# A change to a kernel

A Trainium2 kernel in Tile. Each change is traced through the code before it is run; then its result is given, and at the end why.

## The inputs

The reference program's inputs, by name, type and shape:

~~~text
x: float32 [32, 8, 256, 256]
L0_conv_K_local: float32 [8, 1, 3, 3]
L0_conv_Wp: float32 [128, 8, 3, 3]
L0_conv_bp: float32 [128]
L0_conv_Wu: float32 [8, 128, 1, 1]
L0_conv_bu: float32 [8]
L0_conv_Wg1: float32 [8, 24, 3, 3]
L0_conv_bg1: float32 [8]
L0_conv_Wg2: float32 [8, 8, 1, 1]
L0_conv_bg2: float32 [8]
L1_conv_weight: float32 [8, 8, 3, 3]
L1_conv_bias: float32 [8]
L2_conv_weight: float32 [8, 8, 3, 3]
L2_conv_bias: float32 [8]
L3_conv_weight: float32 [1, 1, 5, 5]
~~~

## The kernel

This version passes the check below.

~~~python
from contextlib import ExitStack
import numpy as np
import concourse.bass as bass
import concourse.tile as tile
from concourse import mybir
from concourse._compat import with_exitstack
F32 = mybir.dt.float32
BF16 = mybir.dt.bfloat16
AF = mybir.ActivationFunctionType
ALU = mybir.AluOpType
AX = mybir.AxisListType
PSUM = bass.MemoryType.PSUM
DRAM = bass.MemoryType.DRAM
P = 128
C = 8
H = W = 256
HB = 16
RB = H // HB
HP, WP = H + 2, W + 2
NPX = RB * W
NCH = NPX // 512
PW = 8
TY, TX = H // RB, W // PW
SY = TY + 1
SN = (TX + 2) * SY + 1
AT = SY + 1
RN = TX * SY - 1
RINGS = (
    (0, 16, PW - 1, PW, -SY, 1, 0),
    (16, 16, 0, PW, SY, 1, 0),
    (32, 8, (RB - 1) * PW, 1, -1 - SY, 3, SY),
    (56, 8, 0, 1, 1 - SY, 3, SY),
)
RING = 80
STEPS = 15
R_, EPS_, BETA_ = 3.9, 0.3, 0.15
FLOOR = -1.0e12
ROUND = 12582912.0
MAX_Q = 127.0
def window(ap, offset, dims):
    return bass.AP(ap.tensor, ap.offset + offset, [list(d) for d in dims])
@with_exitstack
def kernel_body(
    ctx, tc, x, patch, ring, wp, bp, wu, bu, wg1, wga, wgb, bg1, wg2, bg2, w1, b1, w2, b2, w3,
    w3h, eye, gavg, gavr, gsel, out,
):
    nc = tc.nc
    B = x.shape[0]
    keep = ctx.enter_context(tc.tile_pool(name="keep", bufs=1))
    dram = ctx.enter_context(tc.tile_pool(name="dram", bufs=1, space=DRAM))
    small = ctx.enter_context(tc.tile_pool(name="small", bufs=4))
    def const(pool, src, shape, name):
        t = pool.tile(shape, F32, name=name)
        nc.sync.dma_start(t, src)
        return t
    gavg_sb = const(keep, gavg, [P, P], "gavg_sb")
    gavr_sb = const(keep, gavr, [P, P], "gavr_sb")
    gsel_sb = const(keep, gsel, [P, 4], "gsel_sb")
    eye_sb = const(keep, eye, [P, P], "eye_sb")
    ones = keep.tile([P, P], F32, name="ones")
    nc.vector.memset(ones, 1.0)
    stat1 = keep.tile([P, B, 2], F32, name="stat1")
    peak1 = keep.tile([P, B], F32, name="peak1")
    x1_d = [dram.tile([P, NPX], F32, name=f"x1_d{b}") for b in range(B)]
    x3_d = [dram.tile([P, NPX], F32, name=f"x3_d{b}") for b in range(2)]
    def group_stats(psum, bn, dst, avg):
        mv = small.tile([P, 2], F32, name="mv")
        nc.vector.bn_aggr(mv, bn.rearrange("p a b -> p (a b)"))
        ps = psum.tile([P, 512], F32, name="ps")
        nc.tensor.matmul(ps[:, 0:1], avg, mv[:, 0:1], start=True, stop=True)
        nc.vector.tensor_copy(dst[:, 0:1], ps[:, 0:1])
        t = small.tile([P, 4], F32, name="t")
        nc.vector.tensor_tensor(t[:, 0:1], mv[:, 0:1], dst[:, 0:1], ALU.subtract)
        nc.vector.tensor_tensor(t[:, 1:2], t[:, 0:1], t[:, 0:1], ALU.mult)
        nc.vector.tensor_tensor(t[:, 1:2], t[:, 1:2], mv[:, 1:2], ALU.add)
        ps2 = psum.tile([P, 512], F32, name="ps2", tag="ps")
        nc.tensor.matmul(ps2[:, 0:1], avg, t[:, 1:2], start=True, stop=True)
        u = small.tile([P, 4], F32, name="u")
        nc.vector.tensor_scalar(u[:, 0:1], ps2[:, 0:1], 1e-5, None, ALU.add)
        nc.scalar.activation(u[:, 1:2], u[:, 0:1], AF.Sqrt)
        nc.vector.reciprocal(u[:, 2:3], u[:, 1:2])
        nc.vector.tensor_tensor(u[:, 2:3], u[:, 2:3], u[:, 0:1], ALU.mult)
        nc.vector.tensor_tensor(u[:, 3:4], u[:, 2:3], u[:, 1:2], ALU.add)
        nc.vector.tensor_scalar(u[:, 3:4], u[:, 3:4], 0.5, None, ALU.mult)
        nc.vector.reciprocal(dst[:, 1:2], u[:, 3:4])
    def by_group(psum, st):
        sel = small.tile([P, 4, 2], F32, name="sel")
        for j in range(2):
            nc.vector.tensor_scalar(sel[:, :, j], gsel_sb, st[:, j : j + 1], None, ALU.mult)
        ps = psum.tile([P, 512], F32, name="ps")
        nc.tensor.matmul(ps[:, 0:8], ones, sel.rearrange("p a b -> p (a b)"), start=True, stop=True)
        got = small.tile([P, 4, 2], F32, name="got")
        nc.vector.tensor_copy(got.rearrange("p a b -> p (a b)"), ps[:, 0:8])
        return got
    def beside(queue, t, src, q):
        row, long = HB * WP, (HB - 1) * WP - 2
        for i, (p, to, at) in enumerate(((P - C, 1, 0), (0, 0, 1))):
            queue.dma_start(
                t[q + 24 * i : q + 24 * i + 24, :, :].rearrange("p k w -> p (k w)")[
                    :, to * WP : to * WP + long
                ],
                window(src, p * row + at * WP, [[row, C], [1, 3], [1, long]]),
            )
    def top(psum, t, name):
        m = small.tile([P, 1], F32, name=f"m_{name}")
        nc.vector.tensor_reduce(m, t, AX.X, ALU.max, apply_absolute_value=True)
        ps = psum.tile([P, 512], F32, name="ps")
        nc.tensor.matmul(ps[0:1, 0:P], m, eye_sb, start=True, stop=True)
        g = small.tile([1, 1], F32, name=f"g_{name}")
        nc.vector.tensor_reduce(g, ps[0:1, 0:P], AX.X, ALU.max)
        ps2 = psum.tile([P, 512], F32, name="ps2", tag="ps")
        nc.tensor.matmul(ps2[:, 0:1], ones[0:1, :], g, start=True, stop=True)
        got = keep.tile([P, 1], F32, name=f"top_{name}")
        nc.vector.tensor_copy(got, ps2[:, 0:1])
        return got
    with ExitStack() as es:
        wt = es.enter_context(tc.tile_pool(name="wt0", bufs=1))
        dp = es.enter_context(tc.tile_pool(name="drive", bufs=1))
        imp = es.enter_context(tc.tile_pool(name="im", bufs=2))
        qp = es.enter_context(tc.tile_pool(name="quarters", bufs=2))
        hp = es.enter_context(tc.tile_pool(name="h", bufs=3))
        ps_c = es.enter_context(tc.tile_pool(name="ps_c", bufs=3, space=PSUM))
        ps_n = es.enter_context(tc.tile_pool(name="ps_n", bufs=2, space=PSUM))
        psum = es.enter_context(tc.tile_pool(name="ps_a", bufs=3, space=PSUM))
        patch_sb = const(wt, patch, [P, C, P], "patch_sb")
        ring_sb = const(wt, ring, [RING, C, P], "ring_sb")
        wp_sb = const(wt, wp, [72, P], "wp_sb")
        bp_sb = const(wt, bp, [P, 1], "bp_sb")
        wu_sb = const(wt, wu, [P, 4, 32], "wu_sb")
        bu_sb = const(wt, bu, [P, 1], "bu_sb")
        wg1_sb = const(wt, wg1, [P, 3, 3, P], "wg1_sb")
        wga_sb = const(wt, wga, [96, P], "wga_sb")
        wgb_sb = const(wt, wgb, [72, P], "wgb_sb")
        bg1_sb = const(wt, bg1, [P, 1], "bg1_sb")
        wg2_sb = const(wt, wg2, [P, P], "wg2_sb")
        bg2_sb = const(wt, bg2, [P, 1], "bg2_sb")
        for t in (patch_sb, ring_sb):
            flat = t.rearrange("p c m -> p (c m)")
            nc.vector.tensor_scalar(flat, flat, -R_ * (1.0 - BETA_) * EPS_, None, ALU.mult)
        for c in range(C):
            nc.vector.scalar_tensor_tensor(
                patch_sb[:, c, :], eye_sb, -R_ * (1.0 - BETA_) * (1.0 - EPS_), patch_sb[:, c, :],
                ALU.mult, ALU.add,
            )
        xb = wt.tile([P, RB, WP], F32, name="xb")
        nh = wt.tile([P, HB + 2, WP], F32, name="nh")
        zero = wt.tile([C, WP], F32, name="zero")
        hbs = [wt.tile([72, 2, WP], F32, name=f"hb{i}") for i in range(2)]
        states = [wt.tile([P, 4, SN], F32, name=f"state{i}") for i in range(2)]
        rings = [wt.tile([RING, 4, SN], F32, name=f"rings{i}") for i in range(2)]
        for t in (xb, nh, zero, *hbs, *states, *rings):
            nc.gpsimd.memset(t, 0.0)
        xn_d = [dram.tile([C, HP, WP], F32, name=f"xn_d{i}") for i in range(3)]
        xr_d = [dram.tile([P, HB, W], F32, name=f"xr_d{i}") for i in range(3)]
        nr_d = [dram.tile([P, HB, WP], F32, name=f"nr_d{i}") for i in range(3)]
        cr_d = [dram.tile([P, HB, WP], F32, name=f"cr_d{i}") for i in range(3)]
        for t in xn_d:
            nc.sync.dma_start(
                window(t, 0, [[HP * WP, C], [(HP - 1) * WP, 2], [1, WP]]),
                nh[0:C, 0:2, :],
            )
        def inner(c):
            return states[c // 4][:, c % 4, AT : AT + TX * SY].rearrange("p (x y) -> p x y", y=SY)[:, :, 0:TY]
        def spread(half):
            long = 3 * SN + RN
            state = states[half]
            row = state.ap[0][0]
            to = rings[half].rearrange("p c n -> p (c n)")
            for q, n, p, step, far, m, by in RINGS:
                at = p * row + AT + far
                dims = [[step * row, n]] + ([[by, m]] if m > 1 else []) + [[1, long]]
                nc.sync.dma_start(to[q : q + n * m, 0:long], window(state, at, dims))
        def on_rows(t, width):
            return window(t, 0, [[width, P], [C * HB * width, RB], [1, width]])
        def lattice(b):
            xi = xb[:, :, 1 : 1 + W]
            nc.sync.dma_start(xi, x[b].rearrange("c (k r) w -> (c k) r w", k=HB))
            nc.sync.dma_start(
                on_rows(xr_d[b % 3], W), x[b].rearrange("c (k r) w -> (c k) r w", k=HB)
            )
            yield 6
            bn = small.tile([P, RB, 6], F32, name="bn0")
            for r in range(RB):
                nc.vector.bn_stats(bn[:, r, :], xb[:, r, 1 : 1 + W])
            st = small.tile([P, 2], F32, name="st")
            group_stats(psum, bn, st, gavg_sb)
            yield 2
            flat = dp.tile([P, NPX], F32, name="dr")
            nc.vector.tensor_scalar(
                flat.rearrange("p (x r w) -> p r x w", x=TX, r=RB),
                xi.rearrange("p r (x w) -> p r x w", w=PW),
                st[:, 0:1], st[:, 1:2], ALU.subtract, ALU.mult,
            )
            nc.vector.tensor_scalar(xi, xi, st[:, 0:1], st[:, 1:2], ALU.subtract, ALU.mult)
            nc.sync.dma_start(
                window(xn_d[b % 3], WP, [[HP * WP, C], [RB * WP, HB], [1, RB * WP]]),
                xb.rearrange("p r w -> p (r w)"),
            )
            nc.sync.dma_start(on_rows(nr_d[b % 3], WP), xb)
            yield 3
            for t4 in range(TX // 4):
                ps = psum.tile([P, 512], F32, name="ps")
                for j in range(4):
                    nc.tensor.transpose(
                        ps[:, bass.ts(j, P)], flat[:, bass.ts(4 * t4 + j, P)], eye_sb
                    )
                nc.scalar.copy(flat[:, bass.ts(t4, 512)], ps)
                if t4 % 4 == 3:
                    yield 0.5
            dr = flat.rearrange("p (x c y) -> p c x y", x=TX, c=C)
            for c in range(C):
                v = inner(c)
                nc.vector.scalar_tensor_tensor(
                    v, dr[:, c], 1.0, dr[:, c], ALU.subtract, ALU.mult
                )
                if c % 4 == 3:
                    spread(c // 4)
            nc.scalar.mul(flat, flat, BETA_)
            yield 1.5
            for step in range(STEPS):
                for half in range(2):
                    for c in range(4 * half, 4 * half + 4):
                        ps = ps_c.tile([P, 512], F32, name="psc")
                        o = ps.rearrange("p (x y) -> p x y", y=TY)
                        v = inner(c)
                        nc.tensor.matmul(o, patch_sb[:, c, :], v, start=True, stop=False)
                        nc.tensor.matmul(
                            o, ring_sb[:, c, :],
                            rings[half][:, c % 4, 0 : TX * SY].rearrange(
                                "p (x y) -> p x y", y=SY
                            )[:, :, 0:TY],
                            start=False, stop=True,
                        )
                        nc.vector.scalar_tensor_tensor(v, o, FLOOR, dr[:, c], ALU.max, ALU.add)
                        if step < STEPS - 1:
                            nc.vector.scalar_tensor_tensor(v, v, 1.0, v, ALU.subtract, ALU.mult)
                        else:
                            nc.vector.tensor_scalar(
                                dr[:, c], v, 0.0001, 1.0 - 0.0001, ALU.max, ALU.min
                            )
                    if step < STEPS - 1:
                        spread(half)
                    yield 1
            for t4 in range(TX // 4):
                ps = psum.tile([P, 512], F32, name="ps")
                for j in range(4):
                    nc.tensor.transpose(
                        ps[:, bass.ts(j, P)], flat[:, bass.ts(4 * t4 + j, P)], eye_sb
                    )
                nc.vector.tensor_copy(
                    xb[:, :, 1 + 32 * t4 : 33 + 32 * t4].rearrange("p r (x w) -> p r x w", w=PW),
                    ps.rearrange("p (x r w) -> p r x w", x=4, r=RB),
                )
                if t4 % 4 == 3:
                    yield 0.5
            nc.sync.dma_start(on_rows(cr_d[b % 3], WP), xb)
        LATTICE = 11 + 1 + 1.5 + 2 * STEPS + 1
        def beside_blocks(t, src, q, k0, n, pad):
            row = (HB + 2 * pad) * WP
            for i, (p, k) in enumerate(((P - C, k0 - 1), (0, k0 + 1))):
                to = t[q + 24 * i : q + 24 * i + 24, :, :].rearrange("p k w -> p (k w)")
                a, z = max(k, -pad), min(k + n, HB + pad)
                for at, m, source, row_, start in (
                    (a - k, z - a, src, row, p * row + (a + pad) * WP),
                    (0, a - k, zero, WP, 0),
                    (z - k, k + n - z, zero, WP, 0),
                ):
                    if m > 0:
                        long = m * WP - 2
                        nc.scalar.dma_start(
                            to[:, at * WP : at * WP + long],
                            window(source, start, [[row_, C], [1, 3], [1, long]]),
                        )
        def gated(b):
            xn, xr, nr, cr = xn_d[b % 3], xr_d[b % 3], nr_d[b % 3], cr_d[b % 3]
            bn = small.tile([P, NCH, 6], F32, name="bn")
            ext = small.tile([P, 2, NCH], F32, name="ext")
            run = 8 * WP - 2
            def hidden(r2):
                pn = ps_n.tile([P, 512], F32, name="pn")
                late = []
                def second():
                    for hh, r in late:
                        q, i = divmod(r, 4)
                        nc.tensor.matmul(
                            pn[32 * q : 32 * q + 32, :], wu_sb[:, i, :], hh,
                            start=i == 0, stop=i == 3,
                        )
                    late.clear()
                for half in range(2):
                    im = imp.tile([72, 2, 8 * WP], F32, name="im")
                    for dy in range(3):
                        for k in range(2):
                            at = ((2 * r2 + k) * RB + 8 * half + dy) * WP
                            nc.gpsimd.dma_start(
                                im[24 * dy : 24 * dy + 24, k, 0:run],
                                window(xn, at, [[HP * WP, C], [1, 3], [1, run]]),
                            )
                    for rows in ((0, 4, 1, 5), (2, 6, 3, 7)):
                        four = []
                        for i, j in enumerate(rows):
                            ph = psum.tile([P, 512], F32, name="ph", tag="ps")
                            nc.tensor.matmul(
                                ph.rearrange("p (k w) -> p k w", w=W), wp_sb,
                                im[:, :, j * WP : j * WP + W], start=True, stop=True,
                            )
                            hh = hp.tile([P, 512], F32, name="hh", bufs=6)
                            nc.scalar.activation(hh, ph, AF.Relu, bias=bp_sb)
                            four.append((hh, 8 * half + j))
                            if i == 1:
                                second()
                            yield
                        late += four
                second()
                nc.scalar.activation(
                    nh[:, 1 + 2 * r2 : 3 + 2 * r2, 1 : 1 + W],
                    pn.rearrange("p (k w) -> p k w", w=W), AF.Sigmoid, bias=bu_sb,
                )
                if r2 > 0:
                    beside_blocks(hbs[(r2 - 1) % 2], nh, 0, 2 * r2 - 2, 2, 1)
                if r2 == NCH - 1:
                    beside_blocks(hbs[r2 % 2], nh, 0, 2 * r2, 2, 1)
            quarter = {}
            def gate(r2):
                k0 = 2 * r2
                if r2 % 2 == 0:
                    for name, t in (("xq", nr), ("cq", cr)):
                        quarter[name] = qp.tile([P, 4, WP], F32, name=name)
                        nc.scalar.dma_start(quarter[name], t[:, k0 : k0 + 4, :])
                    quarter["ha"] = qp.tile([96, 4, WP], F32, name="ha")
                    for q, t in ((0, nr), (48, cr)):
                        beside_blocks(quarter["ha"], t, q, k0, 4, 0)
                xc = hp.tile([P, 2, W], F32, name="xc", bufs=2)
                nc.scalar.dma_start(xc, xr[:, k0 : k0 + 2, :])
                xq, cq, ha = (
                    quarter[n][:, 2 * (r2 % 2) : 2 * (r2 % 2) + 2, :] for n in ("xq", "cq", "ha")
                )
                pg = ps_n.tile([P, 512], F32, name="pg", tag="pn")
                o = pg.rearrange("p (k w) -> p k w", w=W)
                for s, src in enumerate((xq, cq, nh[:, k0 + 1 : k0 + 3, :])):
                    for dx in range(3):
                        nc.tensor.matmul(
                            o, wg1_sb[:, s, dx, :], src[:, :, dx : dx + W],
                            start=s == dx == 0, stop=False,
                        )
                    yield
                nc.tensor.matmul(o, wga_sb, ha[:, :, 0:W], start=False, stop=False)
                nc.tensor.matmul(o, wgb_sb, hbs[r2 % 2][:, :, 0:W], start=False, stop=True)
                g1 = hp.tile([P, 512], F32, name="g1", tag="gt", bufs=2)
                nc.scalar.activation(g1, pg, AF.Relu, bias=bg1_sb)
                yield
                pq = psum.tile([P, 512], F32, name="pq", tag="ps")
                nc.tensor.matmul(pq, wg2_sb, g1, start=True, stop=True)
                gt = hp.tile([P, 2, W], F32, name="gt", tag="gt", bufs=2)
                nc.scalar.activation(gt.rearrange("p r w -> p (r w)"), pq, AF.Sigmoid, bias=bg2_sb)
                ci = cq[:, :, 1 : 1 + W]
                ni = nh[:, k0 + 1 : k0 + 3, 1 : 1 + W]
                df = hp.tile([P, 2, W], F32, name="df", bufs=1)
                nc.vector.tensor_tensor(df, ci, ni, ALU.subtract)
                nc.vector.tensor_tensor(gt, gt, df, ALU.mult)
                nc.vector.tensor_tensor(gt, gt, ni, ALU.add)
                nc.vector.tensor_tensor(xc, xc, gt, ALU.add)
                flat = xc.rearrange("p k w -> p (k w)")
                nc.vector.bn_stats(bn[:, r2, :], flat)
                nc.vector.tensor_reduce(ext[:, 0, r2 : r2 + 1], flat, AX.X, ALU.max)
                nc.vector.tensor_reduce(ext[:, 1, r2 : r2 + 1], flat, AX.X, ALU.min)
                nc.gpsimd.dma_start(x1_d[b][:, bass.ts(r2, 512)], flat)
                yield
            gates = (None for r2 in range(NCH) for _ in gate(r2))
            for r2 in range(NCH):
                for i, _ in enumerate(hidden(r2)):
                    yield
                    if r2 > 1 and i % 3 == 2:
                        next(gates)
                        yield
            for _ in gates:
                yield
            st = stat1[:, b, :]
            group_stats(psum, bn, st, gavr_sb)
            ext2 = small.tile([P, 2], F32, name="ext2")
            nc.vector.tensor_reduce(ext2[:, 0:1], ext[:, 0, :], AX.X, ALU.max)
            nc.vector.tensor_reduce(ext2[:, 1:2], ext[:, 1, :], AX.X, ALU.min)
            nc.vector.tensor_scalar(ext2, ext2, st[:, 0:1], st[:, 1:2], ALU.subtract, ALU.mult)
            nc.vector.tensor_reduce(peak1[:, b : b + 1], ext2, AX.X, ALU.max, apply_absolute_value=True)
        GATED = NCH * (RB + 5)
        done = 0
        rest = (None for b in range(B) for _ in gated(b))
        for b in range(B):
            at = 0
            for load in lattice(b):
                at += load
                due = ((b - 1.25) * LATTICE + at) * GATED / LATTICE
                while done < due:
                    next(rest)
                    done += 1
        for _ in rest:
            pass
    with ExitStack() as es:
        wt = es.enter_context(tc.tile_pool(name="wt1", bufs=1))
        two = es.enter_context(tc.tile_pool(name="two", bufs=2))
        psum = es.enter_context(tc.tile_pool(name="ps_b", bufs=3, space=PSUM))
        ps_v = es.enter_context(tc.tile_pool(name="ps_v", bufs=5, space=PSUM))
        w1_sb = const(wt, w1, [P, 4, P], "w1_sb")
        b1_sb = const(wt, b1, [P, 1], "b1_sb")
        w2_sb = const(wt, w2, [P, 4, P], "w2_sb")
        b2_sb = const(wt, b2, [P, 1], "b2_sb")
        w3_sb = const(wt, w3, [P, 5, P], "w3_sb")
        w3h_sb = const(wt, w3h, [72, 2, P], "w3h_sb")
        w1f = w1_sb.rearrange("p a b -> p (a b)")
        sc = wt.tile([P, 4], F32, name="sc")
        for j, m in ((0, top(psum, peak1, "x")), (1, top(psum, w1f, "w"))):
            nc.vector.reciprocal(sc[:, j : j + 1], m)
            nc.vector.tensor_scalar(sc[:, j : j + 1], sc[:, j : j + 1], MAX_Q, None, ALU.mult)
        nc.vector.tensor_tensor(sc[:, 2:3], sc[:, 0:1], sc[:, 1:2], ALU.mult)
        nc.vector.reciprocal(sc[:, 3:4], sc[:, 2:3])
        def quantize(dst, t, s):
            nc.vector.tensor_scalar(t, t, s, MAX_Q, ALU.mult, ALU.min)
            nc.vector.tensor_scalar(t, t, -MAX_Q, ROUND, ALU.max, ALU.add)
            nc.scalar.activation(dst, t, AF.Copy, bias=-ROUND)
        w1_bf = wt.tile([P, 4, P], BF16, name="w1_bf")
        quantize(w1_bf.rearrange("p a b -> p (a b)"), w1f, sc[:, 1:2])
        qh = wt.tile([P, HB, WP], BF16, name="qh")
        qb = wt.tile([72, HB, WP], BF16, name="qb")
        xh = wt.tile([P, HB, WP], F32, name="xh")
        xb2 = wt.tile([72, HB, WP], F32, name="xb2")
        xr = wt.tile([P, 2, C, W + 4], F32, name="xr")
        xr2 = wt.tile([72, C, W + 4], F32, name="xr2")
        for t in (qh, qb, xh, xb2, xr, xr2):
            nc.gpsimd.memset(t, 0.0)
        def conv3(src, near, w, i):
            ps = ps_v.tile([P, 512], F32, name="psv")
            o = ps.rearrange("p (k w) -> p k w", w=W)
            for dx in range(3):
                nc.tensor.matmul(
                    o, w[:, dx, :], src[:, 2 * i : 2 * i + 2, dx : dx + W],
                    start=dx == 0, stop=False,
                )
            nc.tensor.matmul(
                o, w[0:72, 3, :], near[:, 2 * i : 2 * i + 2, 0:W], start=False, stop=True
            )
            return ps
        def layer1(b):
            x1 = two.tile([P, NPX], F32, name="x1")
            nc.gpsimd.dma_start(x1, x1_d[b])
            for k in range(4):
                t = two.tile([P, 1024], F32, name="tq")
                nc.vector.tensor_scalar(
                    t, x1[:, bass.ts(k, 1024)], stat1[:, b, 0:1], stat1[:, b, 1:2],
                    ALU.subtract, ALU.mult,
                )
                quantize(
                    qh[:, 4 * k : 4 * k + 4, 1 : 1 + W],
                    t.rearrange("p (r w) -> p r w", w=W), sc[:, 0:1],
                )
            beside(nc.sync, qb, qh, 0)
            x2 = two.tile([P, NPX], F32, name="x2")
            bn = small.tile([P, NCH, 6], F32, name="bn")
            for i in range(NCH):
                ps = conv3(qh, qb, w1_bf, i)
                c = x2[:, bass.ts(i, 512)]
                nc.scalar.activation(c, ps, AF.Identity, bias=b1_sb, scale=sc[:, 3:4])
                nc.vector.tensor_tensor(c, c, x1[:, bass.ts(i, 512)], ALU.add)
                nc.vector.bn_stats(bn[:, i, :], c)
            st = small.tile([P, 2], F32, name="st2")
            group_stats(psum, bn, st, gavr_sb)
            return x2, st
        def layer2(b, x2, st):
            nc.vector.tensor_scalar(
                xh[:, :, 1 : 1 + W], x2.rearrange("p (k w) -> p k w", w=W),
                st[:, 0:1], st[:, 1:2], ALU.subtract, ALU.mult,
            )
            beside(nc.sync, xb2, xh, 0)
            bn = small.tile([P, NCH, 6], F32, name="bn")
            for i in range(NCH):
                ps = conv3(xh, xb2, w2_sb, i)
                c = x2[:, bass.ts(i, 512)]
                nc.vector.scalar_tensor_tensor(c, ps, b2_sb, c, ALU.add, ALU.add)
                nc.vector.bn_stats(bn[:, i, :], c)
            x3 = x3_d[b % 2]
            nc.gpsimd.dma_start(x3, x2)
            st3 = small.tile([P, 2], F32, name="st3")
            group_stats(psum, bn, st3, gavr_sb)
            gs = by_group(psum, st3)
            y = two.tile([P, 2, C, W], F32, name="y")
            for k in range(HB):
                nc.gpsimd.dma_start(
                    y[RB * (k % 8) : RB * (k % 8) + RB, k // 8, :, :],
                    window(x3, k * W, [[C * NPX, RB], [NPX, C], [1, W]]),
                )
            return y, gs
        def layer3(b, y, gs):
            for g in range(4):
                for k in range(2):
                    nc.vector.tensor_scalar(
                        xr[:, k, 2 * g : 2 * g + 2, 2 : 2 + W], y[:, k, 2 * g : 2 * g + 2, :],
                        gs[:, g, 0:1], gs[:, g, 1:2], ALU.subtract, ALU.mult,
                    )
            wide = C * (W + 4)
            for k, p, other in ((0, 0, 1), (1, P - 2, 0)):
                nc.sync.dma_start(
                    xr2[10 * k : 10 * k + 10].rearrange("p c w -> p (c w)")[:, 0 : wide - 4],
                    window(xr, (2 * p + other) * wide, [[2 * wide, 2], [1, 5], [1, wide - 4]]),
                )
            for g in range(4):
                for k in range(2):
                    ps = ps_v.tile([P, 512], F32, name="psv")
                    o = ps.rearrange("p (c w) -> p c w", w=W)
                    for dx in range(5):
                        nc.tensor.matmul(
                            o, w3_sb[:, dx, :], xr[:, k, 2 * g : 2 * g + 2, dx : dx + W],
                            start=dx == 0, stop=False,
                        )
                    nc.tensor.matmul(
                        o, w3h_sb[:, k, :], xr2[:, 2 * g : 2 * g + 2, 0:W],
                        start=False, stop=True,
                    )
                    c = y[:, k, 2 * g : 2 * g + 2, :]
                    nc.vector.tensor_tensor(c, o, c, ALU.add)
            for k in range(2):
                nc.sync.dma_start(
                    out[b, :, k * P : (k + 1) * P, :].rearrange("c p w -> p c w"), y[:, k, :, :]
                )
        twos, threes = {}, {}
        for b in range(B + 3):
            if b >= 3:
                layer3(b - 3, *threes.pop(b - 3))
            if 1 <= b <= B:
                threes[b - 1] = layer2(b - 1, *twos.pop(b - 1))
            if b < B:
                twos[b] = layer1(b)
def laid_out(inputs):
    f = np.float32
    K = inputs["L0_conv_K_local"]
    rows = np.arange(P)
    w3 = np.zeros((P, 5, P), f)
    w3h = np.zeros((72, 2, P), f)
    k5 = inputs["L3_conv_weight"][0, 0]
    patch = np.zeros((P, C, P), f)
    ring = np.zeros((RING, C, P), f)
    for m in rows:
        for dy in range(3):
            for dx in range(3):
                y, x = m // PW + dy - 1, m % PW + dx - 1
                far = (-SY if x < 0 else SY if x >= PW else 0) + (-1 if y < 0 else y >= RB)
                p = y % RB * PW + x % PW
                if far == 0:
                    patch[p, :, m] = K[:, 0, dy, dx]
                for q, n, p0, step, far0, count, by in RINGS:
                    for j in range(count):
                        i, off = divmod(p - p0, step)
                        if far0 + j * by == far and off == 0 and 0 <= i < n:
                            ring[q + i * count + j, :, m] = K[:, 0, dy, dx]
    for dy in range(5):
        for m in rows:
            k = m + dy - 2
            if k < 0:
                w3h[10 + 5 * (k + 2) : 15 + 5 * (k + 2), 1, m] = k5[dy]
            elif k >= P:
                w3h[5 * (k - P) : 5 * (k - P) + 5, 0, m] = k5[dy]
            else:
                w3[k, :, m] = k5[dy]
    def on_rows(w):
        o, i = w.shape[:2]
        a = np.zeros((RB, i, 3, RB, o), f)
        for r in range(RB):
            for dy in range(3):
                if 0 <= r + dy - 1 < RB:
                    a[r + dy - 1, :, :, r, :] = w[:, :, dy, :].transpose(1, 2, 0)
        return a.reshape(RB * i, 3, RB * o)
    def beside(w):
        o, i = w.shape[:2]
        a = np.zeros((2, i, 3, RB, o), f)
        a[0, :, :, 0, :] = w[:, :, 0, :].transpose(1, 2, 0)
        a[1, :, :, RB - 1, :] = w[:, :, 2, :].transpose(1, 2, 0)
        return a.reshape(6 * i, RB * o)
    def whole(w):
        a = np.zeros((P, 4, P), f)
        a[:, 0:3] = on_rows(w)
        a[0 : 6 * w.shape[1], 3] = beside(w)
        return a
    def per_row(v):
        return np.tile(v, RB)[:, None]
    Wg1 = inputs["L0_conv_Wg1"]
    parts = [Wg1[:, C * s : C * s + C] for s in range(3)]
    wgb = np.zeros((72, P), f)
    wgb[0:48] = beside(parts[2])
    wu = np.zeros((P, 4, 4, C), f)
    for r in range(4):
        wu[:, r, r] = inputs["L0_conv_Wu"][:, :, 0, 0].T
    wg2 = np.zeros((RB, C, RB, C), f)
    for r in range(RB):
        wg2[r, :, r, :] = inputs["L0_conv_Wg2"][:, :, 0, 0].T
    pair = np.arange(P) % C // 2
    gavr = (pair[:, None] == pair).astype(f) / f(32)
    gavg = np.zeros((P, P), f)
    gsel = np.zeros((P, 4), f)
    for g in range(4):
        gavg[32 * g : 32 * g + 32, 32 * g : 32 * g + 32] = 1 / 32
        gsel[2 * g, g] = 1
    arrays = dict(
        x=inputs["x"],
        patch=patch,
        ring=ring,
        wp=inputs["L0_conv_Wp"].transpose(2, 1, 3, 0).reshape(72, P),
        bp=inputs["L0_conv_bp"][:, None],
        wu=wu.reshape(P, 4, 4 * C),
        bu=per_row(inputs["L0_conv_bu"]),
        wg1=np.stack([on_rows(w) for w in parts], 1),
        wga=np.concatenate([beside(w) for w in parts[:2]]),
        wgb=wgb,
        bg1=per_row(inputs["L0_conv_bg1"]),
        wg2=wg2.reshape(P, P),
        bg2=per_row(inputs["L0_conv_bg2"]),
        w1=whole(inputs["L1_conv_weight"]),
        b1=per_row(inputs["L1_conv_bias"]),
        w2=whole(inputs["L2_conv_weight"]),
        b2=per_row(inputs["L2_conv_bias"]),
        w3=w3,
        w3h=w3h,
        eye=np.eye(P, dtype=f),
        gavg=gavg,
        gavr=gavr,
        gsel=gsel,
    )
    return {k: np.ascontiguousarray(v) for k, v in arrays.items()}
def program(arrays):
    import concourse.bacc as bacc
    nc = bacc.Bacc("TRN2", target_bir_lowering=False, num_devices=1)
    args = {
        name: nc.dram_tensor(f"in_{name}", a.shape, F32, kind="ExternalInput").ap()
        for name, a in arrays.items()
    }
    out = nc.dram_tensor("out", arrays["x"].shape, F32, kind="ExternalOutput").ap()
    with tile.TileContext(nc) as tc:
        kernel_body(tc, **args, out=out)
    return nc
def kernel(**inputs):
    from concourse.bass_utils import run_bass_kernel_spmd
    arrays = laid_out({k: np.asarray(v) for k, v in inputs.items()})
    nc = program(arrays)
    r = run_bass_kernel_spmd(nc, [{f"in_{k}": a for k, a in arrays.items()}], core_ids=[0])
    return r.results[0]["out"]
~~~

## The check

Each version is built for the chip and then run in the instruction-level simulator with its race detector on. The run must end, and the outputs must be finite and agree with the reference within bounds. A version can fail by a data race, a semaphore race, a deadlock, NaN or inf, wrong values, a read of memory that it has not written, or a refusal by the build. The simulator fills memory that was never written with NaN and refuses most reads of bytes that still belong to an earlier tile. Tile gives a tile its slot at its first write; tiles of one tag take their slots in the order in which the code first writes them, while other ready work may be reordered; a deadlock over slots is found when the kernel is built.

## Change 1, to the kernel above

~~~diff
--- before.py
+++ after.py
@@ -32,6 +32,9 @@
     (56, 8, 0, 1, 1 - SY, 3, SY),
 )
 RING = 80
+CP = 6
+HALF = CP // 2
+RQ = 4
 STEPS = 15
 R_, EPS_, BETA_ = 3.9, 0.3, 0.15
 FLOOR = -1.0e12
@@ -41,7 +44,7 @@
     return bass.AP(ap.tensor, ap.offset + offset, [list(d) for d in dims])
 @with_exitstack
 def kernel_body(
-    ctx, tc, x, patch, ring, wp, bp, wu, bu, wg1, wga, wgb, bg1, wg2, bg2, w1, b1, w2, b2, w3,
+    ctx, tc, x, patch, ring, taps, pick, wp, bp, wu, bu, wg1, wga, wgb, bg1, wg2, bg2, w1, b1, w2, b2, w3,
     w3h, eye, gavg, gavr, gsel, out,
 ):
     nc = tc.nc
@@ -122,8 +125,10 @@
         ps_c = es.enter_context(tc.tile_pool(name="ps_c", bufs=3, space=PSUM))
         ps_n = es.enter_context(tc.tile_pool(name="ps_n", bufs=2, space=PSUM))
         psum = es.enter_context(tc.tile_pool(name="ps_a", bufs=3, space=PSUM))
-        patch_sb = const(wt, patch, [P, C, P], "patch_sb")
-        ring_sb = const(wt, ring, [RING, C, P], "ring_sb")
+        patch_sb = const(wt, patch, [P, CP, P], "patch_sb")
+        ring_sb = const(wt, ring, [RING, CP, P], "ring_sb")
+        taps_sb = const(wt, taps, [P, 9], "taps_sb")
+        pick_sb = const(wt, pick, [P, P], "pick_sb")
         wp_sb = const(wt, wp, [72, P], "wp_sb")
         bp_sb = const(wt, bp, [P, 1], "bp_sb")
         wu_sb = const(wt, wu, [P, 4, 32], "wu_sb")
@@ -137,7 +142,11 @@
         for t in (patch_sb, ring_sb):
             flat = t.rearrange("p c m -> p (c m)")
             nc.vector.tensor_scalar(flat, flat, -R_ * (1.0 - BETA_) * EPS_, None, ALU.mult)
-        for c in range(C):
+        nc.vector.tensor_scalar(taps_sb, taps_sb, -R_ * (1.0 - BETA_) * EPS_, None, ALU.mult)
+        nc.vector.tensor_scalar(
+            taps_sb[:, 4:5], taps_sb[:, 4:5], -R_ * (1.0 - BETA_) * (1.0 - EPS_), None, ALU.add
+        )
+        for c in range(CP):
             nc.vector.scalar_tensor_tensor(
                 patch_sb[:, c, :], eye_sb, -R_ * (1.0 - BETA_) * (1.0 - EPS_), patch_sb[:, c, :],
                 ALU.mult, ALU.add,
@@ -146,9 +155,10 @@
         nh = wt.tile([P, HB + 2, WP], F32, name="nh")
         zero = wt.tile([C, WP], F32, name="zero")
         hbs = [wt.tile([72, 2, WP], F32, name=f"hb{i}") for i in range(2)]
-        states = [wt.tile([P, 4, SN], F32, name=f"state{i}") for i in range(2)]
-        rings = [wt.tile([RING, 4, SN], F32, name=f"rings{i}") for i in range(2)]
-        for t in (xb, nh, zero, *hbs, *states, *rings):
+        states = [wt.tile([P, HALF, SN], F32, name=f"state{i}") for i in range(2)]
+        rings = [wt.tile([RING, HALF, SN], F32, name=f"rings{i}") for i in range(2)]
+        strip = wt.tile([P, RQ + 2, WP], F32, name="strip")
+        for t in (xb, nh, zero, *hbs, *states, *rings, strip):
             nc.gpsimd.memset(t, 0.0)
         xn_d = [dram.tile([C, HP, WP], F32, name=f"xn_d{i}") for i in range(3)]
         xr_d = [dram.tile([P, HB, W], F32, name=f"xr_d{i}") for i in range(3)]
@@ -160,9 +170,9 @@
                 nh[0:C, 0:2, :],
             )
         def inner(c):
-            return states[c // 4][:, c % 4, AT : AT + TX * SY].rearrange("p (x y) -> p x y", y=SY)[:, :, 0:TY]
+            return states[c // HALF][:, c % HALF, AT : AT + TX * SY].rearrange("p (x y) -> p x y", y=SY)[:, :, 0:TY]
         def spread(half):
-            long = 3 * SN + RN
+            long = (HALF - 1) * SN + RN
             state = states[half]
             row = state.ap[0][0]
             to = rings[half].rearrange("p c n -> p (c n)")
@@ -172,9 +182,25 @@
                 nc.sync.dma_start(to[q : q + n * m, 0:long], window(state, at, dims))
         def on_rows(t, width):
             return window(t, 0, [[width, P], [C * HB * width, RB], [1, width]])
+        def edges():
+            nc.sync.dma_start(strip[2:P, 0, 1 : 1 + W], strip[0 : P - 2, RQ, 1 : 1 + W])
+            nc.sync.dma_start(strip[0 : P - 2, RQ + 1, 1 : 1 + W], strip[2:P, 1, 1 : 1 + W])
         def lattice(b):
             xi = xb[:, :, 1 : 1 + W]
             nc.sync.dma_start(xi, x[b].rearrange("c (k r) w -> (c k) r w", k=HB))
+            d2 = dp.tile([P, RQ, W], F32, name="d2")
+            acc = dp.tile([P, RQ, W], F32, name="acc")
+            nc.sync.dma_start(
+                d2.rearrange("p r w -> p (r w)"),
+                window(x, (b * C + CP) * H * W, [[RQ * W, H // RQ], [H * W, 2], [1, RQ * W]]),
+            )
+            own = strip[:, 1 : 1 + RQ, 1 : 1 + W]
+            def tap(dy, dx):
+                nc.vector.scalar_tensor_tensor(
+                    acc, strip[:, dy : dy + RQ, dx : dx + W],
+                    taps_sb[:, 3 * dy + dx : 3 * dy + dx + 1],
+                    d2 if dy == 1 and dx == 0 else acc, ALU.mult, ALU.add,
+                )
             nc.sync.dma_start(
                 on_rows(xr_d[b % 3], W), x[b].rearrange("c (k r) w -> (c k) r w", k=HB)
             )
@@ -197,6 +223,14 @@
                 xb.rearrange("p r w -> p (r w)"),
             )
             nc.sync.dma_start(on_rows(nr_d[b % 3], WP), xb)
+            ps = psum.tile([P, 512], F32, name="ps")
+            nc.tensor.matmul(ps[:, 0:2], pick_sb, st, start=True, stop=True)
+            st2 = small.tile([P, 2], F32, name="st2")
+            nc.vector.tensor_copy(st2, ps[:, 0:2])
+            nc.vector.tensor_scalar(d2, d2, st2[:, 0:1], st2[:, 1:2], ALU.subtract, ALU.mult)
+            nc.vector.scalar_tensor_tensor(own, d2, 1.0, d2, ALU.subtract, ALU.mult)
+            nc.scalar.mul(d2, d2, BETA_)
+            edges()
             yield 3
             for t4 in range(TX // 4):
                 ps = psum.tile([P, 512], F32, name="ps")
@@ -208,25 +242,27 @@
                 if t4 % 4 == 3:
                     yield 0.5
             dr = flat.rearrange("p (x c y) -> p c x y", x=TX, c=C)
-            for c in range(C):
+            for c in range(CP):
                 v = inner(c)
                 nc.vector.scalar_tensor_tensor(
                     v, dr[:, c], 1.0, dr[:, c], ALU.subtract, ALU.mult
                 )
-                if c % 4 == 3:
-                    spread(c // 4)
+                if c % HALF == HALF - 1:
+                    spread(c // HALF)
             nc.scalar.mul(flat, flat, BETA_)
             yield 1.5
+            for dx in range(3):
+                tap(1, dx)
             for step in range(STEPS):
                 for half in range(2):
-                    for c in range(4 * half, 4 * half + 4):
+                    for c in range(HALF * half, HALF * half + HALF):
                         ps = ps_c.tile([P, 512], F32, name="psc")
                         o = ps.rearrange("p (x y) -> p x y", y=TY)
                         v = inner(c)
                         nc.tensor.matmul(o, patch_sb[:, c, :], v, start=True, stop=False)
                         nc.tensor.matmul(
                             o, ring_sb[:, c, :],
-                            rings[half][:, c % 4, 0 : TX * SY].rearrange(
+                            rings[half][:, c % HALF, 0 : TX * SY].rearrange(
                                 "p (x y) -> p x y", y=SY
                             )[:, :, 0:TY],
                             start=False, stop=True,
@@ -240,6 +276,20 @@
                             )
                     if step < STEPS - 1:
                         spread(half)
+                    if half == 0:
+                        for dy in (0, 2):
+                            for dx in range(3):
+                                tap(dy, dx)
+                        if step < STEPS - 1:
+                            nc.vector.scalar_tensor_tensor(own, acc, 1.0, acc, ALU.subtract, ALU.mult)
+                            edges()
+                        else:
+                            nc.vector.tensor_scalar(
+                                own, acc, 0.0001, 1.0 - 0.0001, ALU.max, ALU.min
+                            )
+                    elif step < STEPS - 1:
+                        for dx in range(3):
+                            tap(1, dx)
                     yield 1
             for t4 in range(TX // 4):
                 ps = psum.tile([P, 512], F32, name="ps")
@@ -248,12 +298,27 @@
                         ps[:, bass.ts(j, P)], flat[:, bass.ts(4 * t4 + j, P)], eye_sb
                     )
                 nc.vector.tensor_copy(
-                    xb[:, :, 1 + 32 * t4 : 33 + 32 * t4].rearrange("p r (x w) -> p r x w", w=PW),
-                    ps.rearrange("p (x r w) -> p r x w", x=4, r=RB),
+                    xb[0 : HB * CP, :, 1 + 32 * t4 : 33 + 32 * t4].rearrange(
+                        "p r (x w) -> p r x w", w=PW
+                    ),
+                    ps[0 : HB * CP].rearrange("p (x r w) -> p r x w", x=4, r=RB),
                 )
                 if t4 % 4 == 3:
                     yield 0.5
-            nc.sync.dma_start(on_rows(cr_d[b % 3], WP), xb)
+            nc.sync.dma_start(
+                window(cr_d[b % 3], 0, [[WP, HB * CP], [C * HB * WP, RB], [1, WP]]), xb[0 : HB * CP]
+            )
+            row = HB * WP
+            for q in range(HB // RQ):
+                for c in range(2):
+                    at = (C * RQ * q + CP + c) * row
+                    nc.sync.dma_start(
+                        window(cr_d[b % 3], at, [[WP, HB], [C * row, RQ], [1, WP]]),
+                        window(
+                            strip, (2 * q + c) * (RQ + 2) * WP + WP,
+                            [[8 * (RQ + 2) * WP, HB], [WP, RQ], [1, WP]],
+                        ),
+                    )
         LATTICE = 11 + 1 + 1.5 + 2 * STEPS + 1
         def beside_blocks(t, src, q, k0, n, pad):
             row = (HB + 2 * pad) * WP
@@ -535,8 +600,8 @@
     w3 = np.zeros((P, 5, P), f)
     w3h = np.zeros((72, 2, P), f)
     k5 = inputs["L3_conv_weight"][0, 0]
-    patch = np.zeros((P, C, P), f)
-    ring = np.zeros((RING, C, P), f)
+    patch = np.zeros((P, CP, P), f)
+    ring = np.zeros((RING, CP, P), f)
     for m in rows:
         for dy in range(3):
             for dx in range(3):
@@ -544,12 +609,12 @@
                 far = (-SY if x < 0 else SY if x >= PW else 0) + (-1 if y < 0 else y >= RB)
                 p = y % RB * PW + x % PW
                 if far == 0:
-                    patch[p, :, m] = K[:, 0, dy, dx]
+                    patch[p, :, m] = K[:CP, 0, dy, dx]
                 for q, n, p0, step, far0, count, by in RINGS:
                     for j in range(count):
                         i, off = divmod(p - p0, step)
                         if far0 + j * by == far and off == 0 and 0 <= i < n:
-                            ring[q + i * count + j, :, m] = K[:, 0, dy, dx]
+                            ring[q + i * count + j, :, m] = K[:CP, 0, dy, dx]
     for dy in range(5):
         for m in rows:
             k = m + dy - 2
@@ -601,6 +666,8 @@
         x=inputs["x"],
         patch=patch,
         ring=ring,
+        taps=np.tile(K[CP:, 0].reshape(2, 9), (P // 2, 1)),
+        pick=np.repeat((np.arange(P) == HB * CP)[:, None], P, 1).astype(f),
         wp=inputs["L0_conv_Wp"].transpose(2, 1, 3, 0).reshape(72, P),
         bp=inputs["L0_conv_bp"][:, None],
         wu=wu.reshape(P, 4, 4 * C),
~~~

### Trace

**1. Hunks, in order.**
- Constants: CP=6, HALF=3, RQ=4.
- Arguments: `taps` and `pick` are added.
- Consts: `patch_sb` and `ring_sb` shrink to 6 channels. `taps_sb` [128,9] and `pick_sb` [128,128] are new. Taps are scaled and the centre tap gets an addend.
- Tiles: `states` and `rings` hold 3 channels per half. `strip` [128,6,258] is new and zeroed.
- `inner` and `spread` use HALF, and `edges()` is new.
- `lattice`: new tiles `d2` and `acc` [128,4,256] in `dp`; one load from `x`; a `tap` helper; a pick matmul in PSUM tag "ps"; `st2` in `small`.
- Step loop: PE handles channels 0..5, while VectorE taps handle 6 and 7.
- Output: `xb[0:96]` goes to `cr_d`, plus eight DMAs from `strip`.
- Host: `patch`, `ring`, `taps` and `pick` arrays.

**2. Does the load of `d2` match `taps`?** The source is `[[RQ * W, H // RQ], [H * W, 2], [1, RQ * W]]` at (b·8+6)·65536. Partition p=2Q+c gets channel 6+c, rows 4Q..4Q+3. The first is Q=0, a middle one is Q=31 (rows 124..127), and the last is Q=63 (rows 252..255), ending exactly at the end of channel 7. `np.tile(K[CP:, 0].reshape(2, 9), (P // 2, 1))` gives partition p the kernel of channel 6+p%2, so the two agree.

**3. Which statistics reach `d2`?** `pick` is one in row 96 for every column, so the matmul gives st[96,:] on all partitions. `xb` has partitions c·16+k, so 96 is channel 6, k=0. `gavg` averages partitions 96..127, which are channels 6 and 7. The mean and reciprocal deviation are therefore the right ones. `st2` is copied from PSUM by VectorE before its use as [P,1] scalars. The operands are fp32 SBUF and the output is two columns of one bank, all legal.

**4. Halos.** `edges()` sends strip[p,4] to strip[p+2,0] and strip[p+2,1] to strip[p,5]. Partition p±2 is the same channel one quarter away. Row 0 of p=0,1, row 5 of p=126,127, and columns 0 and 257 stay zero from the memset. Tap slices end at row 6 and column 258, inside the tile. The DMAs' source and destination rows are disjoint. They are tile accesses, so Tile supplies the waits for the following `tap` reads and the earlier reads.

**5. Order of taps.** Before step 0, `tap(1, 0)` writes `acc` = strip[:, 1:5, 0:256]·w + d2, and two more taps follow. At half 0 the dy=0 and dy=2 taps complete nine. Then `own` is rewritten and `edges()` follows. At half 1 the three middle taps start the next sum. At step 7 the same applies. At step 14 half 0 completes the sum, `own` receives the clipped value, and half 1 starts nothing. `nc.scalar.mul(d2, d2, BETA_)` comes after `own` takes the unscaled drive, and before the first `tap`. The weights become -3.9·0.85·0.3·K plus the centre term, as for the patch.

**6. PE half.** Channels 0..2 use states[0] and 3..5 use states[1]. `spread(0)` fires at c=2 and `spread(1)` at c=5. The length is 2·579+543=1701, and `to` holds 1737. The largest source start is AT+SY+1=36 (the fourth ring's last copy); 36+1701=1737 fits. A reader takes channel 2 up to column 1158+542, whose last used element is 1158+541, below 1701. Ring partitions remain 80.

**7. Output layout.** `cr_d` has partition r·8+c and block k. Strip rows with Q=4k+q sit on partition 8k+2q+c and have r=4q+j. The destination offset (32q+6+c)·row + j·8·row + k·WP is exactly that. For q=0,c=0,k=0 this gives partition 6. For q=3,c=1,j=3,k=15 it gives 127, block 15. Source partitions step by 8 in dim 0 only, as the Trainium skill's DMA page demands. The last source partition is 120+7=127. `xb[0:96]` covers channels 0..5 over all r, so every byte of `cr_d` is written. `flat` channels 6 and 7 hold finite scaled drive; their transposed copies go to partitions 96 and up, which are not copied.

**8. Space.** Added: 8192 for `d2` and `acc`, 6192 for `strip`, and about 600 for constants. Removed: 9264 and 2048. Growth is about 3.7 KB on a sum near 200 KB, against about 208 KiB (212992 bytes). It fits with more than 5 KiB over. PSUM gains only one more use of tag "ps", promptly evacuated.

**9. What bounds the iteration?** The PE path has `scalar_tensor_tensor(v, o, FLOOR, dr[:, c], ALU.max, ALU.add)`, so v never falls far below -1e12 and (v-1)·v stays near 1e24. The new path has `tap` with `ALU.mult, ALU.add`, then `(own, acc, 1.0, acc, ALU.subtract, ALU.mult)`. No `FLOOR` appears anywhere. Can `acc` grow without limit?

**10. Numbers.** `d2` is normalized to mean 0 and deviation 1, so it is not confined to [0,1] and many pixels are negative. Take a pixel near -2 with neighbours of order one. `own` there is (-3)(-2)=6, and with total weight about -3.3 for a K summing to one, `acc` is about -15. Next: own 240, acc about -560 from its own share (weight at least 0.7·3.3=2.3). Then own 3e5, acc -7e5; own 5e11, acc -1e12; own 1e24, acc -2e24. The next square is 4e48, above the fp32 maximum of 3.4e38. `own` is therefore +inf around the sixth update of fifteen, and `acc` is -inf at the next tap. The halo and the taps spread it to neighbours.

**11. Does the infinity stay harmless?** With nonnegative K every tap adds -inf, and the final `ALU.max` with 0.0001 would restore a finite value. A tap weight of zero would give 0·inf = NaN, and a positive one (from a negative K) inf-inf. The K values are not printed. Even in the mild case, infinite values are written to `own` and `acc` and moved by `edges()` on many steps, and the clip comes only at step 14. Whether the simulator stops on an intermediate infinity is not in the printed lines, though the listed failures include inf on the way.

**12. Weighing.** Layout, halos, statistics, bounds, space and ordering all close. What remains is the missing floor of step 9, met on every schedule because it depends on data alone. The forecast is a failure by inf in `own` or `acc` during the first lattice, several steps in. Passing remains possible if only the clipped outputs are tested and all K are positive.

Verdict before the run: it produces NaN or inf (chance of passing: 27 in 100).

### Result

The version produced NaN or inf.

~~~text
NonfiniteError: strip_180 has 118349 nonfinite elements, 90.29312133789063%
~~~

## Trying a fix

Steps 9 and 10 found it. The message's `strip_180` is `strip`; 118349 elements at 90.293% make a total of 131072, one 128 by 4 by 256 view such as `own`. A repair must bound `acc` by `FLOOR` before it is squared.

~~~diff
--- before.py
+++ after.py
@@ -282,4 +282,5 @@
                                 tap(dy, dx)
                         if step < STEPS - 1:
+                            nc.vector.tensor_scalar(acc, acc, FLOOR, None, ALU.max)
                             nc.vector.scalar_tensor_tensor(own, acc, 1.0, acc, ALU.subtract, ALU.mult)
                             edges()
~~~

With `acc` at least -1e12, `own` stays near 1e24 at most and the next nine taps remain finite. The last step needs no floor, because its clip already bounds the result. Flooring after the drive is added differs from the PE path only near -1e12, where the drive is below rounding. No tile is added. The remaining risk lies in the output copies from `strip`, which may not have run before the stop, and in summation order. Chance of passing: 78 in 100.

The patched version passed the check.

The run confirms that flooring `acc` before the square lets the check pass; the patched version was not run on a chip. This cures the overflow at its source, adds one VectorE instruction per non-final step and gives up no part of the change. "`own` stays near 1e24 at most" holds for values at the floor: `FLOOR` sets no upper bound, so large positive `acc` rests on the unprinted K.

## Why change 1 failed

The rule comes from the code's arithmetic: an iterated square whose argument can grow needs that argument bounded before it overflows, and `(acc-1)·acc` leaves fp32 once |acc| passes about 1.8e19. Before the change, `ALU.max` with `FLOOR` protected all eight channels. VectorE computes in fp32, so a chip would likely form the same infinities (not run); whether outputs suffer is open, since zero or negative K can give NaN.

The trace in hindsight. The forecast was right, and by the real cause. Step 9 decided it; step 10's growth chain holds when the initial write is counted first. Step 9's "(v-1)·v stays near 1e24" also rests on K for large positive v, since `FLOOR` bounds v only from below.

Step 6 is false in "whose last used element is 1158+541": 31·17+15 = 542, so it is 1158+542 = 1700, still below 1701.

Step 11 left open whether an intermediate infinity stops the run. The message settles that nonfinite elements in `strip`, an intermediate tile, stop it; its count does not separate infinities from NaN. Which lattice pass and step stopped is still not shown. The patched version also ran the output copies from `strip`, so its pass agrees with step 7's layout.

To carry over. When part of an iterated map moves to another engine path, check that every clamp of the old path is carried over or is shown to be unneeded there, and iterate the map by hand on an out-of-range input against the fp32 limit, even if a final clip would hide the overflow.
